# A change to a kernel

A Trainium2 kernel in raw Bass. Each change is traced through the code before it is run; then its result is given, and at the end why.

## The inputs

From the reference program:

~~~python
kernel_name = 'mk_dlrm_tower_d1_rec_r8_09a21f'
~~~

The reference program's inputs, by name, type and shape:

~~~text
dense_ctx: float32 [1024, 16]
ids: int32 [1024, 32]
tbl_0: float32 [1000, 64]
tbl_1: float32 [1000, 64]
tbl_2: float32 [12500, 64]
tbl_3: float32 [1250, 64]
tbl_4: float32 [125000, 64]
tbl_5: float32 [125000, 64]
tbl_6: float32 [1000, 64]
tbl_7: float32 [1250, 64]
tbl_8: float32 [125000, 64]
tbl_9: float32 [1000, 64]
tbl_10: float32 [12500, 64]
tbl_11: float32 [12500, 64]
tbl_12: float32 [1000, 64]
tbl_13: float32 [1250, 64]
tbl_14: float32 [1250, 64]
tbl_15: float32 [1250, 64]
tbl_16: float32 [12500, 64]
tbl_17: float32 [12500, 64]
tbl_18: float32 [1250, 64]
tbl_19: float32 [1000, 64]
tbl_20: float32 [1250, 64]
tbl_21: float32 [12500, 64]
tbl_22: float32 [12500, 64]
tbl_23: float32 [1000, 64]
tbl_24: float32 [1250, 64]
tbl_25: float32 [1250, 64]
tbl_26: float32 [12500, 64]
tbl_27: float32 [1000, 64]
tbl_28: float32 [1000, 64]
tbl_29: float32 [1000, 64]
tbl_30: float32 [1000, 64]
tbl_31: float32 [1000, 64]
W_top1: float32 [512, 512]
b_top1: float32 [512]
W_top2: float32 [512, 256]
b_top2: float32 [256]
W_top3: float32 [256, 1]
L0_rec_W: float32 [496, 64, 64]
~~~

## The kernel

This version passes the check below.

~~~python
from contextlib import ExitStack
import numpy as np
import concourse.bass as bass
from concourse import mybir
ALU = mybir.AluOpType
ACT = mybir.ActivationFunctionType
F32 = mybir.dt.float32
F32R = mybir.dt.float32r
P = 128
B = 1024
F = 32
D = 64
FP = F // 2
HB = 512
HALVES = B // HB
BT = HB // P
NPAIR = F * (F - 1) // 2
NCTX = 16
STEPS = FP * HALVES
UNITS = 2 * NPAIR // 4 + FP // 2
CHUNK = 64
CHUNKS = UNITS // CHUNK
H1, H2 = 512, 256
MLP_BANKS = H1 // P + H2 // P + 1
RING = 3
REDUCE_LAG = 2
REDUCE_BATCH = 3
PRODS = REDUCE_LAG + REDUCE_BATCH
RAW = 2
WSLOTS = 4
GATHERS = 4
X_RING = 4
X_SLOTS = 20
RESIDENT = 6
PIECE = 8
SOME_BY_POOL = (13,9)
ALL_BY_POOL = (13,9)
DVE_PIECES = 1
MLP_STEPS = (2,3,4)
SPREAD = 12
SOON = 1
APART = 4
LO0 = 3
LO1 = 4
G0 = 1
GSTEP = 1
GLEAD = 0
WPULL = 0
def first_pair(i):
    return sum(F - 1 - a for a in range(i))
def step_of(g):
    return g // FP, FP - 1 - g % FP
def resident(g):
    return g % FP < RESIDENT
def fields_to_split(g):
    h, m = step_of(g)
    return [i for i in (2 * m + 1, 2 * m) if i < F - 1 and not (h and resident(g))]
def pool_splits(piece):
    g, i, a, n = piece
    half, s = divmod(g, FP)
    if s >= ALL_BY_POOL[half]:
        return True
    return s >= SOME_BY_POOL[half] and a // PIECE >= DVE_PIECES
def pieces_of_field(i):
    pairs = F - 1 - i
    return [(a, min(PIECE, pairs - a)) for a in range(0, pairs, PIECE)]
def groups_of_step(m):
    return [m] + list(range(FP - 1, m, -1))
def row_fields():
    rows = []
    for g in range(FP):
        m = step_of(g)[1]
        for k in groups_of_step(m):
            if k == m:
                rows.append((NPAIR + m, first_pair(2 * m)))
            else:
                for i in (2 * m, 2 * m + 1):
                    a = first_pair(i) + 2 * k - i - 1
                    rows.append((a, a + 1))
    return rows
def z_row(u):
    return 32 * (u % 4) + 2 * (u % CHUNK // 4)
def w1_rows():
    index = np.zeros((P, CHUNKS), np.int32)
    for u, (a, b) in enumerate(row_fields()):
        index[z_row(u), u // CHUNK] = a
        index[z_row(u) + 1, u // CHUNK] = b
    return index
def make_plan():
    groups, pieces, prepare = [], [], []
    units = 0
    for g in range(STEPS):
        for k in groups_of_step(step_of(g)[1]):
            groups.append((g, k, units))
            units += 1 if k == step_of(g)[1] else 2
        mine = []
        for i in fields_to_split(g):
            for a, n in pieces_of_field(i):
                mine.append(("split_w", len(pieces)))
                pieces.append((g, i, a, n))
        prepare.append((mine, [("transpose", g), ("split_x", (g, 0)), ("split_x", (g, 1))]))
    first = [next(G for G, x in enumerate(groups) if x[0] == g) for g in range(STEPS)] + [len(groups)]
    before = [[] for _ in groups]
    rows = [(odd, t) for odd in (0, 1) for t in range(BT)]
    for g in range(STEPS):
        w, x = prepare[g]
        if g == 0:
            before[0] += [("gather", (a, *row)) for a in range(GATHERS + 1) for row in rows] + w + x
            continue
        begin, end = first[g - 1], first[g]
        if g > FP // 2:
            end -= 2
        if g <= FP:
            at = min(end, begin + SOON)
        else:
            at = min(end, max(first[g - X_RING + 1], end - SPREAD, at + APART))
        for n, piece in enumerate(w):
            spot = max(0, begin - WPULL + n * (end - begin) // len(w))
            before[spot].append(piece)
        before[at] += x[:1]
        if g + GATHERS < STEPS:
            for n, row in enumerate(rows):
                before[at + (GSTEP * n + G0 if g + GATHERS > FP + GLEAD else 0)].append(("gather", (g + GATHERS, *row)))
            if g + GATHERS == FP:
                before[at].append(("gather_w1", 0))
        before[min(end, at + LO0)] += x[1:2]
        before[min(end, at + LO1)] += x[2:]
    plan, done, diagonal = [("context", h) for h in range(HALVES)], 0, -1
    def reduce_up_to(n):
        nonlocal done
        while done < n:
            plan.append(("reduce", done))
            done += 1
    for G, (g, k, u) in enumerate(groups):
        h, m = step_of(g)
        if k == m:
            reduce_up_to(diagonal + 1)
            diagonal = G
            if h and g % FP in MLP_STEPS:
                reduce_up_to(first[FP])
                n = MLP_STEPS.index(g % FP) + 1
                plan += [("layer1_early", 0)] * (n == 1) + [(f"layer{n}", 0)]
        plan += before[G]
        plan.append(("project", G))
        if G + 1 - done >= REDUCE_LAG + REDUCE_BATCH:
            reduce_up_to(done + REDUCE_BATCH)
    plan.append(("layer1_early", HALVES - 1))
    reduce_up_to(len(groups))
    plan += [(f"layer{n}", HALVES - 1) for n in (1, 2, 3)]
    return plan, groups, pieces
def dlrm_tower(nc, dense_ctx, ids, tables, W, W1, b1, W2, b2, W3, w1_index, out):
    plan, groups, pieces = make_plan()
    last_of_chunk = {}
    for G, (g, k, u) in enumerate(groups):
        n = 1 if k == step_of(g)[1] else 2
        for x in range(u, u + n):
            if x % CHUNK == CHUNK - 1:
                last_of_chunk[G] = x // CHUNK
    ctx = ExitStack()
    with ctx:
        def sb(name, shape, dt=F32):
            return ctx.enter_context(nc.sbuf_tensor(name, shape, dt))
        def sem(name):
            return ctx.enter_context(nc.semaphore(name))
        ids_sb = sb("ids_sb", [P, HALVES * BT, F], mybir.dt.int32)
        w1_index_sb = sb("w1_index_sb", [P, CHUNKS], mybir.dt.int32)
        context_rows = sb("context_rows", [P, HALVES * BT, NCTX])
        gathered = sb("gathered", [P, GATHERS, BT, 2, D])
        raw_w = sb("raw_w", [D, RAW, F - 1, D])
        w_split = sb("w_split", [P, WSLOTS, F, D], F32R)
        w_resident = sb("w_resident", [P, 2 * RESIDENT ** 2, D], F32R)
        x_hi = sb("x_hi", [P, X_RING, 2, HB], F32R)
        x_lo = sb("x_lo", [P, X_RING, 2, HB], F32R)
        X = sb("X", [P, X_SLOTS, HB])
        products = sb("products", [P, PRODS, 2, HB])
        diagonal = sb("diagonal", [P, HALVES, HB])
        ident = sb("ident", [P, P])
        ones_window = sb("ones_window", [P, 62])
        diag_window = sb("diag_window", [P, FP, 62])
        z = sb("z", [P, CHUNKS, HB])
        h1 = sb("h1", [P, H1 // P, HB])
        h2 = sb("h2", [P, H2 // P, HB])
        w1_sb = sb("w1_sb", [P, CHUNKS, H1])
        w2_sb = sb("w2_sb", [P, H1 // P, H2])
        w3_sb = sb("w3_sb", [P, H2 // P])
        b1_sb = sb("b1_sb", [P, H1 // P])
        b2_sb = sb("b2_sb", [P, H2 // P])
        y = h1[0:1, 0, :]
        left = ctx.enter_context(nc.psum_tensor("left", [P, RING, 2, HB], F32))
        xT = ctx.enter_context(nc.psum_tensor("xT", [P, HB], F32))
        z_sum = ctx.enter_context(nc.psum_tensor("z_sum", [P, HB], F32))
        ids_loaded = sem("ids_loaded")
        index_loaded = sem("index_loaded")
        context_loaded = sem("context_loaded")
        w1_loaded = sem("w1_loaded")
        mlp_loaded = sem("mlp_loaded")
        raw_loaded = [sem(f"raw_loaded{r}") for r in range(RAW)]
        rows_gathered = [sem(f"rows_gathered{r}") for r in range(GATHERS)]
        constants_zeroed = sem("constants_zeroed")
        ident_ready = sem("ident_ready")
        windows_ready = sem("windows_ready")
        diagonal_zeroed = sem("diagonal_zeroed")
        split_zeroed = sem("split_zeroed")
        transposed = sem("transposed")
        context_placed = sem("context_placed")
        x_hi_natural = sem("x_hi_natural")
        x_copied = sem("x_copied")
        x_lo_natural = sem("x_lo_natural")
        x_hi_doubled = sem("x_hi_doubled")
        x_lo_doubled = sem("x_lo_doubled")
        w_hi_ready = sem("w_hi_ready")
        w_lo_by_dve = sem("w_lo_by_dve")
        w_lo_by_pool = sem("w_lo_by_pool")
        projected = sem("projected")
        multiplied = sem("multiplied")
        reduced = sem("reduced")
        z_copied = sem("z_copied")
        layer_summed = sem("layer_summed")
        layer_copied = sem("layer_copied")
        y_stored = sem("y_stored")
        slot, freed, use, mlp_banks = {}, [], 0, 0
        for what, n in plan:
            if what == "project":
                slot[what, n] = use
                freed.append((multiplied, n + 1))
                use += 1
            elif what in ("layer1_early", "layer2", "layer3"):
                for piece in range(2 if what == "layer1_early" else 1):
                    slot[what.removesuffix("_early"), n, piece] = use
                    mlp_banks += 1 if what == "layer3" else 2
                    freed.append((layer_copied, mlp_banks))
                    use += 1
        def claim(eng, n):
            if n >= RING:
                eng.wait_ge(*freed[n - RING])
            return n % RING
        def groups_through(g):
            return sum(1 for x in groups if x[0] <= g)
        diag_group = [next(G for G, x in enumerate(groups) if x[0] == g) for g in range(STEPS)]
        last_use = {}
        for G, (g, k, u) in enumerate(groups):
            last_use[step_of(g)[0], k] = G
        def units_through(G):
            g, k, u = groups[G]
            return u + (1 if k == step_of(g)[1] else 2)
        loads = [(g, i) for g in range(STEPS) for i in fields_to_split(g)]
        last_piece = {x[:2]: n for n, x in enumerate(pieces)}
        def weights(g, i, part, cell, n):
            s = g % FP
            if resident(g):
                at = 2 * (s * s + (s + 1) * (i % 2)) + cell
                return w_resident[part, at:at + n, :]
            return w_split[part, i % WSLOTS, cell:cell + n, :]
        def wait_w_lo(eng, n):
            by_pool = sum(pool_splits(x) for x in pieces[:n + 1])
            by_dve = n + 1 - by_pool
            if by_pool:
                eng.wait_ge(w_lo_by_pool, by_pool)
            if by_dve:
                eng.wait_ge(w_lo_by_dve, by_dve)
        def x_slot(h, k):
            return (FP * h + FP - 1 - k) % X_SLOTS
        block = ctx.enter_context(nc.Block())
        def split_w_lo(eng, n, made):
            g, i, a, pairs = pieces[n]
            load = loads.index((g, i))
            eng.wait_ge(w_hi_ready, n + 1)
            cell = a + 1 - i % 2
            eng.tensor_tensor(weights(g, i, slice(D, P), cell, pairs), raw_w[:, load % RAW, a:a + pairs, :],
                              weights(g, i, slice(0, D), cell, pairs).bitcast(F32), ALU.subtract).then_inc(made, 1)
        @block.sync
        def _(sp):
            sp.dma_start(ids_sb[:, :, :], ids.rearrange("(t p) f -> p t f", p=P)).then_inc(ids_loaded, 16)
            sp.dma_start(context_rows[:, :, :], dense_ctx.rearrange("(t p) f -> p t f", p=P)).then_inc(context_loaded, 16)
            sp.dma_start(w1_index_sb[:, :], w1_index).then_inc(index_loaded, 16)
            for n, (g, i) in enumerate(loads):
                if n >= RAW:
                    wait_w_lo(sp, last_piece[loads[n - RAW]])
                a, pairs = first_pair(i), F - 1 - i
                sp.dma_start(raw_w[:, n % RAW, 0:pairs, :],
                             W[a:a + pairs].rearrange("p d e -> d p e")).then_inc(raw_loaded[n % RAW], 16)
                if n == 6:
                    sp.dma_start(w2_sb[:, :, :], W2.rearrange("(c p) n -> p c n", p=P)).then_inc(mlp_loaded, 16)
                    with nc.allow_non_contiguous_dma(reason="a few hundred words"):
                        sp.dma_start(w3_sb[:, :], W3.rearrange("(c p) n -> p (c n)", p=P)).then_inc(mlp_loaded, 16)
                        sp.dma_start(b1_sb[:, :], b1.rearrange("(c p) -> p c", p=P)).then_inc(mlp_loaded, 16)
                        sp.dma_start(b2_sb[:, :], b2.rearrange("(c p) -> p c", p=P)).then_inc(mlp_loaded, 16)
            for h in range(HALVES):
                sp.wait_ge(layer_copied, MLP_BANKS * (h + 1))
                sp.dma_start(out[h * HB:(h + 1) * HB, :].rearrange("b o -> o b"), y).then_inc(y_stored, 16)
            sp.wait_ge(y_stored, 16 * HALVES)
        @block.gpsimd
        def _(pool):
            nc.gpsimd.memset(ident[:, :], 0.0).then_inc(constants_zeroed, 1)
            nc.gpsimd.memset(ones_window[:, :], 0.0).then_inc(constants_zeroed, 1)
            nc.gpsimd.memset(diag_window[:, :, :], 0.0).then_inc(constants_zeroed, 1)
            pool.wait_ge(constants_zeroed, 3)
            nc.gpsimd.affine_select(out=ident[:, :], in_=ident[:, :], compare_op=ALU.not_equal, fill=1.0, base=0,
                                    pattern=[[-1, P]], channel_multiplier=1).then_inc(ident_ready, 1)
            pool.wait_ge(ids_loaded, 16)
            def gather(g, odd, t):
                h, m = step_of(g)
                f = 2 * m + odd
                if g >= GATHERS and (odd, t) == (0, 0):
                    pool.wait_ge(transposed, HALVES + g - GATHERS + 1)
                pool.indirect_dma_start(
                    out=gathered[:, g % GATHERS, t, odd, :], out_offset=None, in_=tables[f],
                    in_offset=bass.IndirectOffsetOnAxis(ap=ids_sb[:, h * BT + t, f:f + 1], axis=0),
                ).then_inc(rows_gathered[g % GATHERS], 16)
            def gather_w1():
                pool.wait_ge(index_loaded, 16)
                for c in range(CHUNKS):
                    pool.indirect_dma_start(
                        out=w1_sb[:, c, :], out_offset=None, in_=W1,
                        in_offset=bass.IndirectOffsetOnAxis(ap=w1_index_sb[:, c:c + 1], axis=0),
                    ).then_inc(w1_loaded, 16)
            for what, n in plan:
                if what == "gather":
                    gather(*n)
                elif what == "gather_w1":
                    gather_w1()
                elif what == "split_w" and pool_splits(pieces[n]):
                    split_w_lo(pool, n, w_lo_by_pool)
        @block.vector
        def _(dve):
            nc.vector.memset(diagonal[:, :, :], 0.0).then_inc(diagonal_zeroed, 1)
            nc.vector.memset(w_split[:, 0:WSLOTS:2, 0, :].bitcast(F32), 0.0).then_inc(split_zeroed, 1)
            for g in range(RESIDENT):
                nc.vector.memset(weights(g, 2 * step_of(g)[1], slice(0, P), 0, 1).bitcast(F32), 0.0).then_inc(split_zeroed, 1)
            dve.wait_ge(constants_zeroed, 3)
            nc.vector.memset(ones_window[0:D, 30:31], 1.0).then_inc(windows_ready, 1)
            nc.vector.memset(ones_window[D:P, 31:32], 1.0).then_inc(windows_ready, 1)
            nc.vector.memset(diag_window[D:P, :, 31:32], 1.0).then_inc(windows_ready, 1)
            dve.wait_ge(ident_ready, 1)
            nc.vector.tensor_copy(diag_window[0:NCTX, :, 30], ident[0:NCTX, 0:FP]).then_inc(windows_ready, 1)
            def split_x(g, odd):
                dve.wait_ge(x_hi_natural, 2 * (g + 1))
                dve.wait_ge(x_copied, g + 1)
                h, m = step_of(g)
                if g >= X_RING:
                    dve.wait_ge(projected, groups_through(g - X_RING))
                at = slice(D * odd, D * odd + D)
                nc.vector.tensor_tensor(x_lo[at, g % X_RING, odd, :], X[at, x_slot(h, m), :],
                                        x_hi[at, g % X_RING, odd, :].bitcast(F32), ALU.subtract).then_inc(x_lo_natural, 1)
            def multiply(G):
                g, k, u = groups[G]
                h, m = step_of(g)
                s = slot["project", G] % RING
                dve.wait_ge(projected, G + 1)
                if k == m:
                    if g % FP == 0:
                        dve.wait_ge(context_placed, h + 1)
                    else:
                        dve.wait_ge(reduced, units_through(diag_group[g - 1]))
                    nc.vector.tensor_tensor(diagonal[D:P, h, :], left[D:P, s, 0, :], X[D:P, x_slot(h, k), :],
                                            ALU.mult).then_inc(multiplied, 1)
                    return
                if G >= PRODS:
                    dve.wait_ge(reduced, units_through(G - PRODS))
                nc.vector.tensor_tensor(products[:, G % PRODS, :, :], left[:, s, :, :],
                                        X[:, x_slot(h, k):x_slot(h, k) + 1, :].to_broadcast([P, 2, HB]), ALU.mult).then_inc(multiplied, 1)
            for what, n in plan:
                if what == "split_x":
                    split_x(*n)
                elif what == "split_w" and not pool_splits(pieces[n]):
                    split_w_lo(dve, n, w_lo_by_dve)
                elif what == "project":
                    multiply(n)
        @block.scalar
        def _(act):
            def place_context(h):
                act.wait_ge(transposed, h + 1)
                act.wait_ge(diagonal_zeroed, 1)
                nc.scalar.activation(diagonal[0:NCTX, h, :], xT[0:NCTX, :], ACT.Copy).then_inc(context_placed, 1)
            def read_transposed(g):
                h, m = step_of(g)
                act.wait_ge(transposed, HALVES + g + 1)
                if g >= X_RING:
                    act.wait_ge(projected, groups_through(g - X_RING))
                for odd in (0, 1):
                    at = slice(D * odd, D * odd + D)
                    nc.scalar.activation(x_hi[at, g % X_RING, odd, :], xT[at, :], ACT.Copy).then_inc(x_hi_natural, 1)
                if g >= X_SLOTS:
                    act.wait_ge(multiplied, last_use[step_of(g - X_SLOTS)] + 1)
                nc.scalar.activation(X[:, x_slot(h, m), :], xT[:, :], ACT.Copy).then_inc(x_copied, 1)
                for odd in (0, 1):
                    at, other = slice(D * odd, D * odd + D), slice(D - D * odd, P - D * odd)
                    nc.scalar.activation(x_hi[other, g % X_RING, odd, :], xT[at, :], ACT.Copy).then_inc(x_hi_doubled, 1)
            def double_lo(g, odd):
                act.wait_ge(x_lo_natural, 2 * g + odd + 1)
                at, other = slice(D * odd, D * odd + D), slice(D - D * odd, P - D * odd)
                nc.scalar.activation(x_lo[other, g % X_RING, odd, :], x_lo[at, g % X_RING, odd, :].bitcast(F32),
                                     ACT.Copy).then_inc(x_lo_doubled, 1)
            def round_w(n):
                g, i, a, pairs = pieces[n]
                load = loads.index((g, i))
                act.wait_ge(raw_loaded[load % RAW], 16 * (load // RAW + 1))
                if g >= 2:
                    act.wait_ge(projected, groups_through(g - 2))
                nc.scalar.activation(weights(g, i, slice(0, D), a + 1 - i % 2, pairs),
                                     raw_w[:, load % RAW, a:a + pairs, :], ACT.Copy).then_inc(w_hi_ready, 1)
            def copy_z(G):
                c = last_of_chunk[G]
                act.wait_ge(reduced, CHUNK * (c + 1))
                if c >= CHUNKS:
                    act.wait_ge(layer_summed, MLP_BANKS * (c // CHUNKS - 1) + H1 // P)
                nc.scalar.activation(z[:, c % CHUNKS, :], z_sum[:, :], ACT.Copy).then_inc(z_copied, 1)
            def relu(what, h, piece):
                s = slot[what, h, piece] % RING
                n = MLP_BANKS * h + {"layer1": 0, "layer2": H1 // P}[what] + 2 * piece
                act.wait_ge(mlp_loaded, 64)
                if what == "layer1" and h:
                    act.wait_ge(y_stored, 16 * h)
                for j in (0, 1):
                    c = 2 * piece + j
                    to, bias = (h1, b1_sb) if what == "layer1" else (h2, b2_sb)
                    act.wait_ge(layer_summed, n + j + 1)
                    nc.scalar.activation(to[:, c, :], left[:, s, j, :], ACT.Relu,
                                         bias=bias[:, c:c + 1]).then_inc(layer_copied, 1)
            for what, n in plan:
                if what == "context":
                    place_context(n)
                elif what == "transpose":
                    read_transposed(n)
                elif what == "split_x":
                    double_lo(*n)
                elif what == "split_w":
                    round_w(n)
                elif what == "reduce" and n in last_of_chunk:
                    copy_z(n)
                elif what in ("layer1", "layer2"):
                    for piece in range(2 if what == "layer1" else 1):
                        relu(what, n, piece)
                elif what == "layer3":
                    act.wait_ge(layer_summed, MLP_BANKS * (n + 1))
                    nc.scalar.activation(y, left[0:1, slot[what, n, 0] % RING, 0, :],
                                         ACT.Copy).then_inc(layer_copied, 1)
        @block.tensor
        def _(pe):
            def transpose_context(h):
                if h == 0:
                    pe.wait_ge(ident_ready, 1)
                    pe.wait_ge(context_loaded, 16)
                else:
                    pe.wait_ge(context_placed, h)
                for t in range(BT):
                    ins = nc.tensor.transpose(xT[0:NCTX, t * P:(t + 1) * P], context_rows[:, h * BT + t, :], ident[:, :])
                ins.then_inc(transposed, 1)
            def transpose_x(g):
                pe.wait_ge(rows_gathered[g % GATHERS], 16 * 2 * BT * (g // GATHERS + 1))
                if g == 0:
                    pe.wait_ge(context_placed, HALVES)
                else:
                    pe.wait_ge(x_hi_doubled, 2 * g)
                for t in range(BT):
                    ins = nc.tensor.transpose(xT[:, t * P:(t + 1) * P],
                                              gathered[:, g % GATHERS, t, :, :].rearrange("p a d -> p (a d)"), ident[:, :])
                ins.then_inc(transposed, 1)
            def project(G):
                g, k, u = groups[G]
                m = step_of(g)[1]
                if k == m:
                    pe.wait_ge(x_hi_doubled, 2 * (g + 1))
                    pe.wait_ge(x_lo_doubled, 2 * (g + 1))
                    if fields_to_split(g):
                        wait_w_lo(pe, last_piece[g, 2 * m])
                    pe.wait_ge(split_zeroed, 1 + RESIDENT)
                s = claim(pe, slot["project", G])
                for odd in ([0] if k == m else [0, 1]):
                    w = weights(g, 2 * m + odd, slice(0, P), 2 * (k - m - odd), 2).rearrange("p a e -> p (a e)")
                    nc.tensor.matmul(left[:, s, odd, :], w, x_hi[:, g % X_RING, odd, :], start=True, stop=False)
                    ins = nc.tensor.matmul(left[:, s, odd, :], w, x_lo[:, g % X_RING, odd, :], start=False, stop=True)
                ins.then_inc(projected, 1)
            def reduce(G):
                g, k, u = groups[G]
                h, m = step_of(g)
                if G == 0:
                    pe.wait_ge(windows_ready, 4)
                pe.wait_ge(multiplied, G + 1)
                told = 0
                for j in range(1 if k == m else 2):
                    v = u + j
                    q, t = v % 4, v % CHUNK // 4
                    if v % CHUNK == 0 and v:
                        pe.wait_ge(z_copied, v // CHUNK)
                    window = diag_window[:, m, :] if k == m else ones_window[:, :]
                    ins = nc.tensor.matmul(z_sum[32 * q:32 * q + 32, :], window[:, 30 - 2 * t:62 - 2 * t],
                                           diagonal[:, h, :] if k == m else products[:, G % PRODS, j, :],
                                           start=(t == 0), stop=(t == CHUNK // 4 - 1))
                    if v % CHUNK == CHUNK - 1 and v + 1 < units_through(G):
                        ins.then_inc(reduced, 1)
                        told += 1
                ins.then_inc(reduced, j + 1 - told)
            def layer1(h, early):
                pe.wait_ge(w1_loaded, 16 * CHUNKS)
                pe.wait_ge(z_copied, CHUNKS * (h + 1) - early)
                for piece in (0, 1):
                    s = claim(pe, slot["layer1", h, piece]) if early else slot["layer1", h, piece] % RING
                    for j in (0, 1):
                        n = 2 * piece + j
                        for c in range(CHUNKS - 1) if early else [CHUNKS - 1]:
                            ins = nc.tensor.matmul(left[:, s, j, :], w1_sb[:, c, n * P:(n + 1) * P], z[:, c, :],
                                                   start=(c == 0), stop=(c == CHUNKS - 1))
                        if not early:
                            ins.then_inc(layer_summed, 1)
            def layer2(h):
                pe.wait_ge(mlp_loaded, 64)
                s = claim(pe, slot["layer2", h, 0])
                for n in range(H2 // P):
                    for c in range(H1 // P):
                        if n == 0:
                            pe.wait_ge(layer_copied, MLP_BANKS * h + c + 1)
                        ins = nc.tensor.matmul(left[:, s, n, :], w2_sb[:, c, n * P:(n + 1) * P], h1[:, c, :],
                                               start=(c == 0), stop=(c == H1 // P - 1))
                    ins.then_inc(layer_summed, 1)
            def layer3(h):
                s = claim(pe, slot["layer3", h, 0])
                for c in range(H2 // P):
                    pe.wait_ge(layer_copied, MLP_BANKS * h + H1 // P + c + 1)
                    ins = nc.tensor.matmul(left[0:1, s, 0, :], w3_sb[:, c:c + 1], h2[:, c, :],
                                           start=(c == 0), stop=(c == H2 // P - 1))
                ins.then_inc(layer_summed, 1)
            for what, n in plan:
                if what == "context":
                    transpose_context(n)
                elif what == "transpose":
                    transpose_x(n)
                elif what == "project":
                    project(n)
                elif what == "reduce":
                    reduce(n)
                elif what in ("layer1_early", "layer1"):
                    layer1(n, what == "layer1_early")
                elif what == "layer2":
                    layer2(n)
                elif what == "layer3":
                    layer3(n)
def kernel(**inputs):
    import concourse.bacc as _bacc
    from concourse.bass_utils import run_bass_kernel_spmd as _run
    nc = _bacc.Bacc("TRN2", target_bir_lowering=False, num_devices=1)
    arrays = {}
    def given(name, a):
        a = np.ascontiguousarray(a)
        arrays[f"in_{name}_dram"] = a
        return nc.dram_tensor(f"in_{name}_dram", a.shape, mybir.dt.from_np(a.dtype), kind="ExternalInput").ap()
    tables = [given(f"tbl_{f}", inputs[f"tbl_{f}"]) for f in range(F)]
    args = [given(n, inputs[n]) for n in ("L0_rec_W", "W_top1", "b_top1", "W_top2", "b_top2", "W_top3")]
    ctx_and_ids = [given(n, inputs[n]) for n in ("dense_ctx", "ids")]
    index = given("w1_rows", w1_rows())
    out = nc.dram_tensor("out_0_dram", (B, 1), F32, kind="ExternalOutput").ap()
    dlrm_tower(nc, *ctx_and_ids, tables, *args, index, out)
    r = _run(nc, [arrays], core_ids=[0])
    return r.results[0]["out_0_dram"]
~~~

## The check

Each version is built for the chip and then run in the instruction-level simulator with its race detector on. The run must end, and the outputs must be finite and agree with the reference within bounds. A version can fail by a data race, a semaphore race, a deadlock, NaN or inf, wrong values, a read of memory that it has not written, or a refusal by the build. The simulator fills memory that was never written with NaN and refuses most reads of bytes that still belong to an earlier tile.

## Change 1, to the kernel above

~~~diff
--- before.py
+++ after.py
@@ -33,19 +33,24 @@
 X_SLOTS = 20
 RESIDENT = 6
 PIECE = 8
-SOME_BY_POOL = (13,9)
+SOME_BY_POOL = (13,7)
 ALL_BY_POOL = (13,9)
 DVE_PIECES = 1
-MLP_STEPS = (2,3,4)
-SPREAD = 12
+MLP_STEPS = (1,2,3)
+SPREAD = 10
 SOON = 1
-APART = 4
+APART = 2
 LO0 = 3
-LO1 = 4
-G0 = 1
+LO1 = 3
+G0 = 2
 GSTEP = 1
-GLEAD = 0
+GLEAD = 4
 WPULL = 0
+LATE = 100
+GEND = 0
+GFROM = 6
+GRATE = 8
+GOFF = 0
 def first_pair(i):
     return sum(F - 1 - a for a in range(i))
 def step_of(g):
@@ -111,16 +116,21 @@
         if g > FP // 2:
             end -= 2
         if g <= FP:
-            at = min(end, begin + SOON)
+            at = min(end, max(begin + SOON, end - LATE))
+            early = min(end, begin + SOON)
         else:
             at = min(end, max(first[g - X_RING + 1], end - SPREAD, at + APART))
+            early = at
         for n, piece in enumerate(w):
             spot = max(0, begin - WPULL + n * (end - begin) // len(w))
             before[spot].append(piece)
         before[at] += x[:1]
         if g + GATHERS < STEPS:
             for n, row in enumerate(rows):
-                before[at + (GSTEP * n + G0 if g + GATHERS > FP + GLEAD else 0)].append(("gather", (g + GATHERS, *row)))
+                spot = early + (GSTEP * n + G0 if g + GATHERS > FP + GLEAD else 0)
+                if g + GATHERS < GEND:
+                    spot = max(spot, first[GFROM] + (len(rows) * (g + GATHERS - GFROM - 1) + n) * GRATE // 8 - GOFF)
+                before[spot].append(("gather", (g + GATHERS, *row)))
             if g + GATHERS == FP:
                 before[at].append(("gather_w1", 0))
         before[min(end, at + LO0)] += x[1:2]
~~~

### Trace

1. The hunks in order.
   - `SOME_BY_POOL` second entry 9→7: which engine makes some `w_split` low halves; semaphores `w_lo_by_pool`, `w_lo_by_dve`.
   - `MLP_STEPS` (2,3,4)→(1,2,3): plan place of half 0's MLP layers; `left` ring slots, `z`, `h1`, `layer_copied`.
   - `SPREAD`, `APART`, `LO1`: plan places of `transpose` and `split_x`; `x_hi`, `x_lo`, `xT`, `X`.
   - `G0`, `GLEAD`, `spot`/`early`: plan places of gathers; `gathered`, `rows_gathered`.
   - `LATE`, `GEND`, `GFROM`, `GRATE`, `GOFF`: new names used only in `make_plan`.

2. The new names first. For `g <= FP`, `max(begin + SOON, end - LATE)` has `end - 100`, and a step of half 0 has at most 16 groups, so it is always `begin + 1`; `early` equals `at`. `g + GATHERS < GEND` is never true with `GEND = 0`. The remaining effect is on places, and on which engine makes some `w_split` low halves. No buffer, shape or operand form is new.

3. Group starts: step s has 1+s groups, so `first[16]=136`, then 137, 139, 142, 146, 151, 157, 164, 172, 181, 191, 202, 214, 227, 241, 256; total 272. Pool, DVE, ACT and PE walk one plan, so a wait between them is safe from deadlock when its producer stands earlier in the plan. That is the test for each moved item.

4. Transposes. For g=17, end=135 and `at=max(105,125,123)=125`. g=18: end=137, at=max(120,127,127)=127. g=19: at=136. g=20: max(137,134,138)=138. g=21: 140. g=22: 145. g=23: 152. Then end-10: 160, 169, 179, 190, 202, 215, 229, 244. `read_transposed` waits `projected >= groups_through(g - X_RING)`, which is `first[g-3]`. For g=19 that is 136 projections with at=136, and `before[136]` stands ahead of `project(136)`: groups 0..135 are already in the plan. g=18 needs 120, placed at 127. Every entry respects `first[g-3]`.

5. Could a transpose now overtake the previous step's `split_x`? g=17 has its low splits at 128, g=18 its transpose at 127. PE's `transpose_x(18)` needs `x_hi_doubled >= 36`, which ACT gives in `read_transposed(17)` at 125, independent of `split_x(17)`. The early rewrite hits `x_hi` slot 2, while g=17 uses slot 1. DVE's wait of 36 on `x_hi_natural` being passed by count 38 is harmless, as ACT is its sole producer and the Trainium skill states ScalarE is strict FIFO. The same holds for g=20 at 138 before g=19's splits at 139, and g=21 at 140 before 141.

6. Low splits: both go at `min(end, at+3)`, list order keeping odd=0 first. Places for g=17..22 are 128, 130, 139, 141, 143, 148, rising, so `x_lo_natural >= 2*g + odd + 1` keeps its meaning. They precede `first[g]`, where `project` waits `x_lo_doubled`, because `end <= first[g]`. For g=1 at=end=1 and `before[1]` still precedes `project(1)`. The `x_lo` overwrite is held by `projected >= groups_through(g - X_RING)` in `split_x`.

7. `X` slots: g%20. g=17,18,19 land in unused slots. g=20 waits `multiplied >= last_use[(0,15)]+1 = 122`; it is placed at 138. g=31 needs k=4, used at group 132; placed at 244. Closed.

8. Gathers. Targets 17..20 (g=13..16) are now bunched at `early`; later targets go at at+2+n. The first row waits `transposed >= HALVES + g - GATHERS + 1` in terms of the target, and is appended after `before[at] += x[:1]`, so the transpose that frees the ring slot is ahead. Rows for target 21 occupy 127..134, target 22 129..136, target 23 138..145, target 24 140..147. Their transposes are at 140, 145, 152, 160, after the last row in each case. For target 31 (g=27) rows end at 190+9=199, below 272 and 244. Targets interleave, but each has its own `rows_gathered[g % 4]`, and reuse of one semaphore needs the transpose that consumed its previous 128. Bunching eight row DMAs is the form used for targets up to 16.

9. MLP placement. At G=137 (g=17), `reduce_up_to(diagonal + 1)` reaches 137, so group 136's reduce and all of half 0's are in the plan, with `copy_z` for chunk 3 at group 135. `layer1_early` needs `z_copied` 3 and `layer1` 4: both earlier. `w1_loaded` comes from the plan at step 12; `mlp_loaded` from SP's seventh load.

10. Ring uses by hand. Projections 0..136 take uses 0..136. Layer 1 takes 137, 138 (slots 2, 0), claiming on `multiplied` 135 and 136. Project 137 is use 139, waits `multiplied` 137. Project 138 is use 140, waits `layer_copied` 2. Layer 2 is use 141 at G=139, waits `layer_copied` 4. Projects 139..141 are 142..144, waiting `multiplied` 138, 139 and `layer_copied` 6. Layer 3 is use 145 at G=142, waits `multiplied` 140. Each producer's plan entry is earlier, and nothing separates early from late layer 1, so its open accumulation slots stay untouched.

11. Does anything overwrite MLP data? `copy_z` for chunk 4 waits `layer_summed >= 4`; that chunk ends at the end of step 23, long after. `y` aliases `h1` row 0, written after `layer_summed` 7, past layer 2's reads. Half 1's relu waits `y_stored` 16.

12. Pool splitting. s=7 (i=17,16; 14 and 15 pairs) moves the pieces at a=8; s=8 (i=15,14) those at a=8 and 16. Both engines and `wait_w_lo` use the same `pool_splits`, and counts run in piece order, since spots run from `begin` upward within each step. SP's raw reuse and PE's project wait both counts. Is the old `w_split` content still being read? `round_w` waits `projected >= groups_through(g-2)`: for g=23 that is 157, with spots from 157; the pool write follows through `w_hi_ready >= n + 1`. Slots i%4 repeat every second step, so that is the right distance. Operands are all SBUF, the same legal subtract on Pool, inputs both starting at partition 0.

13. Is Pool stuck behind a gather when these splits fall due? Its last gather before spot 157 waits a transpose at or before 152, earlier in the plan and independent of those splits. No cycle appears.

14. No fault was found. The riskiest access is Pool's new `w_split` write at steps 23 and 24, closed by `eng.wait_ge(w_hi_ready, n + 1)` behind ACT's `projected` wait; next is the ring with the layers one step earlier, closed by `eng.wait_ge(*freed[n - RING])`. The forecast is a pass.

Verdict before the run: it passes the check (chance of passing: 94 in 100).

### Result

The version passed the check.

## Why change 1 passed

A near version deadlocked:

~~~text
DeadlockException: Deadlock detected!
simulate(): machine quiescent with 5 timeline(s) still parked — deadlock:
  Core 0: PE waits for PL, PL waits for PE.
  Core 0: PE is stuck at I-3821 (EventSemaphore, just before kernel.py:463): rows_gathered0 (Sem107) is 496 and must be >= 512. PL I-519 (DMACopy, kernel.py:313) would add 16, but comes 1 instruction after I-518, where PL is stuck; 32 more instructions would add to it.
  Core 0: PL is stuck at I-518 (RegisterMove, just before kernel.py:313): transposed (Sem116) is 14 and must be >= 15. PE I-3825 (Matmult, kernel.py:463) would add 1, but comes 4 instructions after I-3821, where PE is stuck; 19 more instructions would add to it.
[cut]
~~~

From that version to this one:

~~~diff
--- before.py
+++ after.py
@@ -47,4 +47,5 @@
 GLEAD = 4
 WPULL = 0
+LATE = 100
 GEND = 0
 GFROM = 6
@@ -116,7 +117,9 @@
             end -= 2
         if g <= FP:
-            at = min(end, begin + SOON)
+            at = min(end, max(begin + SOON, end - LATE))
+            early = min(end, begin + SOON)
         else:
             at = min(end, max(first[g - X_RING + 1], end - SPREAD, at + APART))
+            early = at
         for n, piece in enumerate(w):
             spot = max(0, begin - WPULL + n * (end - begin) // len(w))
@@ -125,6 +128,6 @@
         if g + GATHERS < STEPS:
             for n, row in enumerate(rows):
-                spot = at + (GSTEP * n + G0 if g + GATHERS > FP + GLEAD else 0)
-                if g + GATHERS < FP + GEND:
+                spot = early + (GSTEP * n + G0 if g + GATHERS > FP + GLEAD else 0)
+                if g + GATHERS < GEND:
                     spot = max(spot, first[GFROM] + (len(rows) * (g + GATHERS - GFROM - 1) + n) * GRATE // 8 - GOFF)
                 before[spot].append(("gather", (g + GATHERS, *row)))
~~~

The riskiest point is where gather rows fall against the transposes. PE's `transpose_x` needs all eight rows of its step, and Pool's first row of a target waits for the transpose four steps back. Every row must therefore stand in Pool's order ahead of the first gather that waits on its own transpose. This rule comes from the code's waits and Pool's in-order stream.

`if g + GATHERS < GEND`, with `GEND = 0`, is never true, so target 12's rows all go at `early` = 29. Target 16's first row and transpose 12 both go at 67.

The near version tested `g + GATHERS < FP + GEND`, true for targets up to 15. Target 12's rows then went to 21 + 40 + n, that is 61 to 68. The last row, at 68, fell behind target 16's first gather at 67.

The message fits exactly. `rows_gathered0` is 496 = 384 + 7·16 of 512, so one row is missing. `transposed` is 14, and target 16 needs 2 + 16 − 4 + 1 = 15, which is transpose 12. PE waits for Pool's row, and Pool waits for PE's transpose. The `early` lines are inert here, because `end - LATE` never exceeds `begin + SOON`.

On a chip. No chip run of this version is shown, and a pass in the simulator leaves that open.

The trace in hindsight. The forecast was right. Step 2 decided it: it found the `GEND` clause never true, the very condition that the near version had open. Step 8 then checked that rows precede their transposes (target 21 at 127 to 134 against 140; target 24 at 140 to 147 against 160). Recounted, the group starts, transpose places, ring uses 137 to 145 and wait values all agree with the code. The pass settles, for the simulator, the doubts about transposes ahead of the previous step's low splits (127 before 128), the layers one step earlier, and Pool's added splits.

To carry over. When a schedule edit moves gathers on one in-order queue, compute each target's last row position against the first later gather on that queue that waits for that target's consumer. Evaluate the guard's constants first, since a guard that is always false and one that is often true can differ by one term.
